# A change to a kernel

A Trainium2 kernel in raw Bass. Each change is traced through the code before it is run; then its result is given, and at the end why.

## The inputs

From the reference program:

~~~python
kernel_name = 'mk_seq_preln_d1_jaxref_r4_5e5b03'
~~~

The reference program's inputs, by name, type and shape:

~~~text
L0_attn_hidden_states: float32 [2, 2048, 256]
L0_attn_Wq: float32 [256, 256]
L0_attn_bq: float32 [256]
L0_attn_Wk: float32 [256, 256]
L0_attn_bk: float32 [256]
L0_attn_Wv: float32 [256, 256]
L0_attn_bv: float32 [256]
L0_attn_Wo: float32 [768, 256]
L0_attn_bo: float32 [256]
L0_attn_Wg: float32 [256, 3]
L0_attn_bg: float32 [3]
L0_attn_Wc: float32 [1024, 256]
L0_attn_bc: float32 [256]
L0_attn_Ws: float32 [256, 1]
L0_attn_bs: float32 [1]
L0_ffn_ln1_w: float32 [256]
L0_ffn_ln2_w: float32 [256]
L0_ffn_wqkv: float32 [384, 256]
L0_ffn_wo: float32 [256, 256]
L0_ffn_gate_w: float32 [8, 256]
L0_ffn_w13: float32 [8, 1024, 256]
L0_ffn_w2: float32 [8, 256, 512]
~~~

## The kernel

This version passes the check below. Parts that the changes do not touch are left out, as marked.

~~~python
from contextlib import ExitStack
import concourse.bass as bass
import numpy as np
from concourse import mybir
F32 = mybir.dt.float32
BF16 = mybir.dt.bfloat16
I32 = mybir.dt.int32
U32 = mybir.dt.uint32
ALU = mybir.AluOpType
ACT = mybir.ActivationFunctionType
AX = mybir.AxisListType
P = 128
B, L, H = 2, 2048, 256
C = H // P
T = B * L // P
TB = L // P
# ... lines 17 to 21 left out
SCALE = 0.25
NH, NKV, HD = 16, 4, 16
GRP = NH // NKV
QKVW = (NH + 2 * NKV) * HD
E = 8
FFN = 512
NEG = -1e30
class Names(dict):
    def __getattr__(self, name):
        return self[name]
class Chain:
    def __init__(self, eng, sem, base=0):
        self.eng, self.sem, self.base, self.k = eng, sem, base, 0
# ... lines 35 to 47 left out
def build(nc, x, Wq, bq, Wk, bk, Wv, bv, Wo, bo, Wg, bg, Wc, bc, Ws, bs,
          ln1_w, ln2_w, wqkv, wo, gate_w, w13, w2, cos_t, sin_t, out):
    with ExitStack() as whole:
        def sb(name, shape, dt=F32, ctx=whole):
            return ctx.enter_context(nc.sbuf_tensor(name, shape, dt))
        def ps(name, shape, dt=F32, ctx=whole):
            return ctx.enter_context(nc.psum_tensor(name, shape, dt))
        stage_sems = []
        def sem(name):
            stage_sems.append(nc.alloc_semaphore(name=name))
            return stage_sems[-1]
# ... lines 59 to 63 left out
        ident = sb("ident", [P, P])
        ones = sb("ones", [P, P])
        x1 = sb("x1", [P, T, H])
        halfpow = sb("halfpow", [P, 1])
        x_rows = x.rearrange("b (t p) h -> p (b t) h", p=P)
        with ExitStack() as layer1:
# ... lines 70 to 82 left out
            GS = sb1("GS", [P, T, 4])
# ... lines 84 to 90 left out
    x_rows, x1, base, xnT, ident, ones, GS = v.x_rows, v.x1, v.base, v.xnT, v.ident, v.ones, v.GS
    G = 4
    with ExitStack() as ctx:
        stats = sb("stats", [P, 2, G, 6], F32, ctx)
        mv = sb("mv", [P, 2, G, 2], F32, ctx)
# ... lines 96 to 98 left out
        pT = ps("pT", [P, 2, 2, C, P], F32, ctx)
        pG = ps("pG", [P, 512], F32, ctx)
        x_in = [sem(f"x_in{k}") for k in range(G)]
        w_in, small_in, const0, const1 = sem("w_in"), sem("small_in"), sem("const0"), sem("const1")
# ... lines 103 to 108 left out
            def _(sp):
                def load(i, k):
                    sp.dma_start(x1[:, i * G + k, :], x_rows[:, i * G + k, :]).then_inc(x_in[k], 16)
                for k in range(G):
                    load(0, k)
                with sp.Fori(1, T // G) as i:
                    for k in range(G):
                        sp.wait_ge(x_in[k], 16 * i)
                        load(i, k)
# ... lines 118 to 209 left out
    base, xnT, ident, ones, GS = v.base, v.xnT, v.ident, v.ones, v.GS
# ... lines 211 to 232 left out
                def _(sp):
                    sp.wait_ge(s32_out, 1)
                    for b in range(B):
                        sp.dma_start(srow[b:b + 1, :].rearrange("a (t n) -> a t n", n=P),
                                     S32[b * TB:(b + 1) * TB, :]).then_inc(srow_in, 16)
                    sp.wait_ge(srow_in, 16 * B)
# ... lines 239 to 345 left out
            prob = sb("prob", [P, 2, 512], F32, c3)
# ... lines 347 to 364 left out
                def _(pool):
                    nc.gpsimd.iota(iota_i[:, :], pattern=[[1, P]], base=0, channel_multiplier=0).then_inc(iota_in, 1)
                    pool.wait_ge(iota_in, 1)
                    nc.gpsimd.tensor_copy(iota_f[:, :], iota_i[:, :]).then_inc(iota_done, 1)
                    pool.wait_ge(sel_mm, B)
                    for t in list(range(0, TB * B, CT)):
                        last = nc.gpsimd.tensor_tensor(base[:, t:t + CT, :], base[:, t:t + CT, :],
                                                       v.bo_b[:, :].unsqueeze(1).to_broadcast([P, CT, H]), ALU.add)
                        last.then_inc(bo_in, 1)
# ... lines 374 to 522 left out
def stage4(nc, layer, sb, ps, sem, env):
    v = Names(env)
    base, xnT, ident, GS, x1 = v.base, v.xnT, v.ident, v.GS, v.x1
    HALF = WIN // 2
    TOK = TB * WIN + HALF
    CW = TOK // 3
# ... lines 529 to 535 left out
    with ExitStack() as ctx:
# ... lines 537 to 546 left out
        stats = sb("stats4", [P, 2, 6], F32, ctx)
        mv = sb("mv4", [P, 2, 2], F32, ctx)
# ... lines 549 to 551 left out
        pS = ps("pS4", [P, 2, 512], F32, ctx)
        pPT = ps("pPT4", [P, 512], F32, ctx)
        pO = ps("pO4", [P, 2, 512], F32, ctx)
# ... lines 555 to 558 left out
        with nc.Block() as block:
            @block.gpsimd
            def _(pool):
                nc.gpsimd.memset(block_p[:, :, :], 0.0).then_inc(s.zero4, 1)
                for t in range(T):
                    k = t % 2
                    pool.wait_ge(s.z_mv, t + 1)
                    nc.gpsimd.tensor_scalar(rstd[:, k, 0:1], mv[:, k, 1:2], 0.25, 1e-6, ALU.mult, ALU.add).then_inc(s.pow_in, 1)
                    pool.wait_ge(s.pow_in, t + 1)
                    if t >= 2:
                        pool.wait_ge(s.x1_out, t - 1)
                    nc.gpsimd.tensor_tensor(rstd[:, k, 1:2], rstd[:, k, 0:1], v.halfpow[:, :], ALU.pow).then_inc(s.z_rstd, 1)
# ... lines 571 to 644 left out
            def _(act):
                def projected(n):
                    b, g, w, m = pieces[n]
                    act.wait_ge(s.qk_mm, n + 1)
                    dst = (kT if w else qT)[:, m, b, g * CW:(g + 1) * CW]
                    if w:
                        nc.scalar.activation(dst, pQK[:, n % 2, 0:CW], ACT.Identity, bias=v.bqk[:, 1, m:m + 1]).then_inc(s.qk_out, 1)
                    else:
                        nc.scalar.activation(dst, pQK[:, n % 2, 0:CW], ACT.Identity, bias=bqs[:, m:m + 1],
                                             scale=SCALE).then_inc(s.qk_out, 1)
# ... lines 655 to 683 left out
            def _(dve):
# ... lines 685 to 718 left out
                def norm(t):
# ... lines 720 to 724 left out
                    nc.vector.scalar_tensor_tensor(out=x1[:, t, :], in0=z[:, k, :], scalar=rstd[:, k, 1:2],
                                                   in1=x1[:, t, :], op0=ALU.mult, op1=ALU.add).then_inc(s.x1_out, 1)
                nc.vector.tensor_scalar(bqs[:, :], v.bqk[:, 0, :], SCALE, None, ALU.mult).then_inc(s.bq_in, 1)
                dve.wait_ge(s.wvT_mm, 1)
                nc.vector.tensor_copy(wvT[:, :, :].rearrange("p m h -> p (m h)"), pO[:, 0, :]).then_inc(s.wvT_out, 1)
                dve.wait_ge(s.wvo_mm, 1)
                nc.vector.tensor_copy(wvo[:, :, :].rearrange("p c h -> p (c h)"), pO[:, 1, :]).then_inc(s.wvo_out, 1)
# ... lines 732 to 745 left out
def stages_layer2(nc, whole, sb, ps, sem, env):
    v = Names(env)
    with ExitStack() as late:
        ln2_b = sb("ln2_b", [P, H], F32, late)
        woT = sb("woT", [P, C, H], F32, late)
        gwT = sb("gwT", [P, C, E], F32, late)
        pad_at = sb("pad_at", [P, E], I32, late)
        mv5 = sb("mv5", [P, T, 2], F32, late)
        jrow_i = sb("jrow_i", [P, NTAB], I32, late)
        jrow, ej, before, rowf = (sb(n, [P, NTAB], F32, late) for n in ("jrow", "ej", "before", "rowf"))
        steps = sb("steps", [P, T], F32, late)
        padf, ntile, ends = (sb(n, [P, E], F32, late) for n in ("padf", "ntile", "ends"))
        counts = sb("counts", [P, E], F32, late)
        tile_expert, tile_in = (sb(n, [P, NTAB], I32, late) for n in ("tile_expert", "tile_in"))
        queue = nc.dram_tensor("queue", [E * CAP + P, REC], F32).ap()
# ... lines 761 to 767 stand in the diff
            w2T = sb("w2T", [P, FFN // P, E * H], F32, att)
            stage7(nc, sb, ps, sem, locals(), v)
# ... lines 770 to 942 stand in the diff
ROWS = NPART * HD
CH = L // 512
# ... lines 945 to 948 left out
NG = B * NKV
KSTEPS = [(c, kt) for c in range(CH) for kt in key_order(c)]
STEPS = [(gi, c, kt) for gi in range(NG) for c, kt in KSTEPS]
# ... lines 952 to 957 stand in the diff
    items = []
    for gi in range(NG):
        for c in range(CH):
# ... lines 961 to 965 left out
        at = items.index(("M", k))
# ... lines 967 to 972 left out
def schedule():
    items = background()
    done, total = [], 0
    for item in items:
        total += cost(item)
        done.append(total)
    ends, now = [], 0
    for gi, c, kt in STEPS:
# ... lines 981 to 988 stand in the diff
        while hull and hull[-1][0] == x:
            hull.pop()
# ... lines 991 to 997 stand in the diff
        if x >= hull[-1][0]:
            level = total
# ... lines 1000 to 1004 left out
        at = upto
    assert at == len(items)
    return before, beside
def contexts(s):
    if s >= 1 and STEPS[s - 1][2] == 0 and s > 1:
        return [CH * STEPS[s - 2][0] + STEPS[s - 2][1]]
    return []
class Plan:
# ... lines 1013 to 1018 stand in the diff
        self.bank, self.clear, self.count = {}, {}, {}
        counts = {"copied": 0, "mrow_out": 0, "unit_max": 0, "o_put": 0}
        last = [None] * BANKS
        for n, item in enumerate(order):
            by = {"K": "copied", "Q": "copied", "M": "mrow_out", "U": "unit_max", "O": "o_put"}[item[0]]
# ... lines 1024 to 1027 left out
        for k in range(CH * NG):
            self.units_through[k] = max(self.count[x] for x in order if x[0] == "U" and CH * x[1] + x[3] // 4 == k)
        self.last_unit = {x: CH * x[1] + x[3] // 4 for x in order
# ... lines 1031 to 1039 stand in the diff
        mask_row = sb("mask_row", [P, 512], F32, ctx)
        junk = sb("junk6", [P, 2, 512], BF16, ctx)
        mask_kq = sb("mask_kq", [P, P], BF16, ctx)
        Qt = sb("Qt", [P, TB, GRP, ROWS], BF16, ctx)
        Kt = sb("Kt", [P, TB, ROWS], BF16, ctx)
        rem = sb("rem", [P, 2, TB, GRP * HD], F32, ctx)
        KT = sb("KT", [P, 2, L], BF16, ctx)
        QT = sb("QT", [P, 2, GRP, L], BF16, ctx)
        VV = sb("VV", [P, 2, TB, 32], F32, ctx)
        prob = sb("prob6", [P, 3, GRP, 512], F32, ctx)
        mx = sb("mx", [P, GRP, TB, CH], F32, ctx)
        mneg = sb("mneg", [P, 2, 4, GRP], F32, ctx)
        mrem = sb("mrem", [P, 2, 4, GRP], F32, ctx)
        mpart = sb("mpart", [P, TB, GRP, 3], BF16, ctx)
# ... lines 1054 to 1068 stand in the diff
                now = src if part == 0 else rests[part - 1]
                ch.link(ns.tensor_copy(parts(at[0]), now), apart=True)
                for n in at[1:]:
                    ns.tensor_copy(parts(n), parts(at[0])).then_inc(copied, 1)
                if part < 2:
                    ch.link(ns.tensor_tensor(rests[part], now, parts(at[0]), ALU.subtract), apart=True)
        def split_queries(ns, ch, copied, t0, g, room):
            q = QKV[:, t0:t0 + TB, g * GRP * HD:(g + 1) * GRP * HD].rearrange("p t (h d) -> p t h d", d=HD)
            split(ns, ch, copied, q, lambda n: Qt[:, :, :, n * HD:(n + 1) * HD], PARTS_Q,
                  [r.rearrange("p t (h d) -> p t h d", d=HD) for r in room])
# ... lines 1079 to 1084 stand in the diff
                    sp.wait_ge(s.mrow_out, k + 1)
                    if k >= 2:
                        sp.wait_ge(mrow_in[k % 2], 64 * (k // 2))
                    for h in range(GRP):
                        sp.dma_start(QT[ROWS:ROWS + 3, par, h, cols], mrow[3 * h:3 * h + 3, cols]).then_inc(mrow_in[k % 2], 16)
                for n in range(2):
                    sp.wait_ge(mrow_in[n], 32 * CH * NG)
            @block.gpsimd
            def _(pool):
                nc.gpsimd.memset(mask_row[:, :], 0.0).then_inc(s.zero, 1)
                nc.gpsimd.memset(VV[:, :, :, :], 0.0).then_inc(s.zero, 1)
                nc.gpsimd.tensor_copy(identb[:, :], ident[:, :]).then_inc(s.masks_b, 1)
# ... lines 1097 to 1099 left out
                nc.gpsimd.memset(VV[:, :, :, HD:HD + 1], 1.0).then_inc(s.vv_init, 1)
                nc.gpsimd.memset(maskf[:, :], 0.0).then_inc(s.zero, 1)
                pool.wait_ge(s.zero, 3)
                nc.gpsimd.affine_select(out=maskf[:, :], in_=maskf[:, :], compare_op=ALU.is_ge, fill=NEG, base=0,
# ... lines 1104 to 1111 stand in the diff
                    if gi >= 1:
# ... lines 1113 to 1120 stand in the diff
                def values_in(gi):
                    t0, g = gi // NKV * TB, gi % NKV
# ... lines 1123 to 1125 left out
                    nc.gpsimd.tensor_copy(VV[:, gi % 2, :, 0:HD], QKV[:, t0:t0 + TB, at:at + HD]).then_inc(s.vparts, 1)
                def maxima_parts(k):
                    tiles = slice(4 * (k % CH), 4 * (k % CH) + 4)
                    pool.wait_ge(s.nmax, k + 1)
                    if k >= CH:
                        pool.wait_ge(s.m_mm, k - CH + 1)
# ... lines 1132 to 1134 left out
                    mch.link(nc.gpsimd.tensor_copy(mpart[:, tiles, :, 1], mrem[:, 0]))
                    mch.link(nc.gpsimd.tensor_tensor(mrem[:, 1], mrem[:, 0], mpart[:, tiles, :, 1], ALU.subtract))
# ... lines 1137 to 1153 stand in the diff
                        pe.wait_ge(s[name], count)
                    return plan.bank[item]
                def beside(item):
                    kind = item[0]
                    bank = take(item)
                    if kind == "M":
                        k = item[1]
                        pe.wait_ge(s.mparts, k + 1)
                        for j in range(4):
                            src = mpart[:, 4 * (k % CH) + j, :, :].rearrange("p h a -> p (h a)")
# ... lines 1164 to 1167 left out
                    if kind in "KQ":
                        f = item[-1]
                        if kind == "K" or gi == 0:
                            pe.wait_ge(s.qchain, 10 * gi + 5)
                            pe.wait_ge(s.kparts, 6 * gi + 3)
                        if kind == "Q":
                            pe.wait_ge(s.qchain, 10 * gi + 10)
                            pe.wait_ge(s.kparts, 6 * gi + 6)
                        for j in range(8):
                            t = 8 * f + j
                            src = Kt[:, t, :] if kind == "K" else Qt[:, t, item[2], :]
# ... lines 1179 to 1183 left out
                    if part == 0 and qt % 8 == 0:
                        pe.wait_ge(s.copied, plan.count[("Q", gi, h, qt // 8)])
# ... lines 1186 to 1189 left out
                def pair(n, pr, between):
# ... lines 1191 to 1194 left out
                    if kt == 0 and pr == 0:
                        pe.wait_ge(mrow_in[c % 2], 64 * ((CH * gi + c) // 2) + 64)
                    for hh in range(2):
                        h = 2 * pr + hh
                        p = GRP * n + h
                        if p >= NSC:
                            pe.wait_ge(s.head_exp, p - NSC + 1)
# ... lines 1202 to 1210 left out
                def values(n):
                    gi, c, kt = STEPS[n]
                    lo = max(0, kt - 4 * c) * P
                    pe.wait_ge(s.head_exp, GRP * n + GRP)
                    if kt == 0:
                        if n:
                            pe.wait_ge(s.o_out, CH * gi + c)
# ... lines 1218 to 1223 left out
                def chunk_out(k):
                    pe.wait_ge(s.o_out, k + 1)
                    bank = take(("O", k))
# ... lines 1227 to 1234 stand in the diff
                for n in range(len(STEPS)):
                    extra = plan.beside[n]
# ... lines 1237 to 1253 left out
                        chunk_out(k)
                values(last_step)
# ... lines 1256 to 1262 stand in the diff
                        par = item[1] % 2
                        act.wait_ge(s.turn_mm, plan.count[item])
                        cols = slice(item[-1] * 1024, item[-1] * 1024 + 1024)
                        dst = KT[0:ROWS, par, cols] if item[0] == "K" else QT[0:ROWS, par, item[2], cols]
                        nc.scalar.copy(dst, pMb[bank][0:ROWS, :]).then_inc(s.copied, 1)
                    if item[0] == "M":
                        k = item[1]
                        act.wait_ge(s.m_mm, k + 1)
                        if k >= CH:
# ... lines 1272 to 1279 stand in the diff
                    p = GRP * n + h
                    if n >= 3 and h == 0:
                        act.wait_ge(s.pv, n - 2)
                    act.wait_ge(s.head_mm, p + 1)
                    nc.scalar.activation(prob[:, n % 3, h, lo:512], pS[:, p % NSC, lo:512], ACT.Exp,
                                         scale=SCALE).then_inc(s.head_exp, 1)
                for h in range(GRP):
                    exponential(0, h)
                for n in range(len(STEPS)):
                    extra = plan.beside[n]
                    for place, head in enumerate((0, 1, None, 2, 3)):
                        for x in extra[place * len(extra) // 5:(place + 1) * len(extra) // 5]:
                            beside(x)
                        if n + 1 < len(STEPS) and head is not None:
# ... lines 1294 to 1305 stand in the diff
                dve.sem_inc(s.kparts, 3)
                def beside(item):
# ... lines 1308 to 1310 left out
                    dve.wait_ge(s.unit_mm, plan.count[item])
                    w = unit_width(qt, part)
                    if part == qt // 4:
                        if plan.count[item] <= 2:
                            dve.wait_ge(s.masks, 1)
                        else:
                            dve.wait_ge(s.unit_max, plan.count[item] - 2)
# ... lines 1318 to 1323 left out
                    if item in plan.last_unit:
                        k = plan.last_unit[item]
                        c = k % CH
                        dve.wait_ge(s.unit_max, plan.count[item])
# ... lines 1328 to 1332 left out
                def chunk(k, n):
# ... lines 1334 to 1336 left out
                    nc.vector.tensor_copy(oS[:, :], pO[:, :]).then_inc(s.o_out, 1)
# ... lines 1338 to 1363 left out
NTAB = MAXT + 2
def stage7(nc, sb, ps, sem, env, base_env):
    v, u = Names(env), base_env
    x1, ident, ones, QKV = u.x1, u.ident, u.ones, v.QKV
    w13T, w2T = v.w13T, v.w2T
    G = 4
    NQ = T // G
    LATE = NQ + 3
    R = 4
    RP = 3
# ... lines 1374 to 1376 left out
    with ExitStack() as ctx:
        mv = v.mv5
# ... lines 1379 to 1387 left out
        raw = sb("raw8", [P, R, 512], F32, ctx)
# ... lines 1389 to 1402 left out
        both = sb("both7", [P, 2, G, E], F32, ctx)
# ... lines 1404 to 1410 left out
        pW = ps("pW8", [P, RP, 512], F32, ctx)
# ... lines 1412 to 1418 left out
        raw_in = [sem(f"r_raw_in{k}") for k in range(R)]
# ... lines 1420 to 1424 left out
        with nc.Block() as block:
# ... lines 1426 to 1449 left out
            def _(pool):
                def root1(q):
                    four = slice(G * q, G * q + G)
# ... lines 1453 to 1456 left out
                def root2(q):
                    four = slice(G * q, G * q + G)
# ... lines 1459 to 1464 left out
                def residual(q):
                    pool.wait_ge(s.x2, G * q + G)
                    pool.wait_ge(s.xl, G * q + G)
                    four = slice(G * q, G * q + G)
# ... lines 1469 to 1508 left out
            def _(pe):
# ... lines 1510 to 1516 left out
                def project(i):
                    pe.wait_ge(s.aT_out, i + 1)
                    if i >= 2:
                        pe.wait_ge(s.x2, 2 * i - 2)
                    for j in range(2):
                        for c in range(C):
                            last = nc.tensor.matmul(pX[:, 2 * (i % 2) + j, :], aT[:, i % 2, j, c, :], v.woT[:, c, :],
                                                    start=(c == 0), stop=(c == C - 1))
                        last.then_inc(s.proj, 1)
# ... lines 1526 to 1595 left out
            def _(act):
# ... lines 1597 to 1607 left out
                def normal(q):
# ... lines 1609 to 1612 left out
                    for t in range(G * q, G * q + G):
                        nc.scalar.activation(xl[:, t % G, :], x1[:, t, :], ACT.Identity, bias=mv[:, t, 0:1],
                                             scale=rstd[:, 1, t:t + 1]).then_inc(s.xl, 1)
# ... lines 1616 to 1790 left out
def stage8(nc, sb, ps, sem, env, base_env):
    v, u = Names(env), base_env
    ident = u.ident
    with ExitStack() as ctx:
        w13T, w2T = v.w13T, v.w2T
        with ExitStack() as c2:
            FC = FFN // P
            R = 4
# ... lines 1799 to 1830 left out
                def _(sp):
                    def load(j, k):
                        row = sp.value_load(v.tile_in[0:1, bass.ds(j, 1)], min_val=0, max_val=E * CAP)
                        sp.dma_start(xq[:, k, :], v.queue[bass.ds(row, P), :]).then_inc(xq_in[k], 16)
                    for k in range(R):
                        load(k, k)
                    with sp.Fori(0, MAXT // R - 1) as i:
                        for k in range(R):
                            wait_apart(sp, s.x_T, R * i + k + 1)
                            wait_apart(sp, s.tail_in, R * i + k + 1)
                            load(R * i + k + R, k)
# ... lines 1842 to 1866 left out
                    def turn(j, k, i):
                        pe.wait_ge(xq_in[k], 16 * i + 16)
                        pe.wait_ge(s.x_out, j + 1)
                        for c in range(C):
                            last = nc.tensor.transpose(pX[:, c, :], xq[:, k, c * P:(c + 1) * P], ident[:, :])
                        last.then_inc(s.x_T, 1)
# ... lines 1873 to 1969 left out
        def _(sp):
            out_rows = u.out.rearrange("b l h -> (b l h)").rearrange("(a n) -> a n", a=P)
            acc_rows = v.acc[0:B * L, :].rearrange("l h -> (l h)").rearrange("(a n) -> a n", a=P)
            sp.dma_start(out_rows, acc_rows).then_inc(put, 16)
            sp.wait_ge(put, 16)
# ... lines 1975 to 1980 left out
def kernel(**inputs):
# ... lines 1982 to 1988 left out
    for name, a in arrays.items():
        args.append(nc.dram_tensor(name, a.shape, mybir.dt.from_np(a.dtype), kind="ExternalInput").ap())
    args.append(nc.dram_tensor("out_0_dram", (B, L, H), F32, kind="ExternalOutput").ap())
# ... lines 1992 to 1994 left out
~~~

## The check

Each version is built for the chip and then run in the instruction-level simulator with its race detector on. The run must end, and the outputs must be finite and agree with the reference within bounds. A version can fail by a data race, a semaphore race, a deadlock, NaN or inf, wrong values, a read of memory that it has not written, or a refusal by the build. The simulator fills memory that was never written with NaN and refuses most reads of bytes that still belong to an earlier tile.

## Change 1, to the kernel above

~~~diff
--- before.py
+++ after.py
@@ -761,7 +761,6 @@
         acc = nc.dram_tensor("acc", [B * L + P, H], F32).ap()
         with ExitStack() as att:
             QKV = sb("QKV", [P, T, QKVW], F32, att)
-            stage5(nc, sb, ps, sem, locals(), v)
             stage6(nc, sb, ps, sem, locals(), v)
             v.free_semaphores()
             w13T = sb("w13T", [P, C, E * 2 * FFN], F32, att)
@@ -770,173 +769,6 @@
             v.free_semaphores()
             stage8(nc, sb, ps, sem, locals(), v)
         stage9(nc, sb, ps, sem, locals(), v)
-def stage5(nc, sb, ps, sem, env, base_env):
-    v, u = Names(env), base_env
-    x1, ident, QKV = u.x1, u.ident, v.QKV
-    G = 4
-    NQ = T // G
-    NP = T // 2
-    QK = (NH + NKV) * HD
-    with ExitStack() as ctx:
-        ln1_b = sb("ln1_b", [P, H], F32, ctx)
-        wqkvT = sb("wqkvT", [P, C, QKVW], F32, ctx)
-        raw = sb("raw5", [P, 6, H], F32, ctx)
-        scaled = sb("scaled5", [P, 3, H], F32, ctx)
-        wsum = sb("wsum5", [P, 2, 3], F32, ctx)
-        cosb = sb("cosb", [P, TB, HD // 2], F32, ctx)
-        sinb = sb("sinb", [P, TB, HD // 2], F32, ctx)
-        stats = sb("stats5", [P, T, 6], F32, ctx)
-        mv = v.mv5
-        vare = sb("vare5", [P, T], F32, ctx)
-        rms = sb("rms5", [P, T], F32, ctx)
-        xT = sb("xT5", [P, 2, 2, C, P], F32, ctx)
-        byc = sb("byc5", [P, 2, 2, QK], F32, ctx)
-        bys = sb("bys5", [P, 2, 2, QK], F32, ctx)
-        pT = ps("pT5", [P, 2, 2, C, P], F32, ctx)
-        pQ = ps("pQ5", [P, 4, 512], F32, ctx)
-        pW = ps("pW5", [P, 2, 512], F32, ctx)
-        names = ("raw_in", "small_in", "ln_in", "w_times", "w_mean", "w_ready", "wT_mm", "wT_out", "stats", "mv", "vare",
-                 "rms", "xT_mm", "xT_out", "qkv_mm", "qkv_out")
-        s = Names({n: sem("q_" + n) for n in names})
-        turned, by_cos, by_sin = ([sem(f"q_{n}{k}") for k in range(2)] for n in ("turned", "by_cos", "by_sin"))
-        def rotate(eng, ns, side, n):
-            t = 2 * n + side
-            k = n % 2
-            pos = t % TB
-            eng.wait_ge(s.qkv_out, t + 1)
-            if n >= 2:
-                eng.wait_ge(turned[side], n - 1)
-            src = QKV[:, t, 0:QK].rearrange("p (n d) -> p n d", d=8)
-            for done, dst, table in ((by_cos, byc, cosb), (by_sin, bys, sinb)):
-                ns.tensor_tensor(dst[:, side, k, :].rearrange("p (n d) -> p n d", d=8), src,
-                                 table[:, pos, :].unsqueeze(1).to_broadcast([P, QK // 8, 8]),
-                                 ALU.mult).then_inc(done[side], 1)
-            eng.wait_ge(by_cos[side], n + 1)
-            eng.wait_ge(by_sin[side], n + 1)
-            o = QKV[:, t, 0:QK].rearrange("p (n a d) -> p n a d", a=2, d=8)
-            yc, ys = (y[:, side, k, :].rearrange("p (n a d) -> p n a d", a=2, d=8) for y in (byc, bys))
-            ns.tensor_tensor(o[:, :, 0, :], yc[:, :, 0, :], ys[:, :, 1, :], ALU.subtract)
-            ns.tensor_tensor(o[:, :, 1, :], yc[:, :, 1, :], ys[:, :, 0, :], ALU.add).then_inc(turned[side], 1)
-        with nc.Block() as block:
-            @block.sync
-            def _(sp):
-                sp.dma_start(ln1_b[:, :], u.ln1_w.partition_broadcast(P)).then_inc(s.ln_in, 16)
-                sp.dma_start(raw[:, 0:3, :], u.wqkv.rearrange("(t p) h -> p t h", p=P)).then_inc(s.raw_in, 16)
-                sp.dma_start(raw[:, 3:5, :], u.wo.rearrange("(t p) h -> p t h", p=P)).then_inc(s.raw_in, 16)
-                sp.dma_start(raw[0:E, 5, :], u.gate_w).then_inc(s.raw_in, 16)
-                sp.dma_start(v.ln2_b[:, :], u.ln2_w.partition_broadcast(P)).then_inc(s.small_in, 16)
-                sp.dma_start(cosb[:, :, :], u.cos_t.rearrange("(t p) n -> p t n", p=P)).then_inc(s.small_in, 16)
-                sp.dma_start(sinb[:, :, :], u.sin_t.rearrange("(t p) n -> p t n", p=P)).then_inc(s.small_in, 16)
-            @block.tensor
-            def _(pe):
-                def turn(i):
-                    if i >= 2:
-                        pe.wait_ge(s.xT_out, i - 1)
-                    for j in range(2):
-                        for c in range(C):
-                            last = nc.tensor.transpose(pT[:, i % 2, j, c, :], x1[:, 2 * i + j, c * P:(c + 1) * P],
-                                                       ident[:, :])
-                    last.then_inc(s.xT_mm, 1)
-                def project(i):
-                    pe.wait_ge(s.xT_out, i + 1)
-                    for j in range(2):
-                        t = 2 * i + j
-                        if t >= 4:
-                            pe.wait_ge(s.qkv_out, t - 3)
-                        for c in range(C):
-                            last = nc.tensor.matmul(pQ[:, t % 4, 0:QKVW], xT[:, i % 2, j, c, :], wqkvT[:, c, :],
-                                                    start=(c == 0), stop=(c == C - 1))
-                        last.then_inc(s.qkv_mm, 1)
-                turn(0)
-                turn(1)
-                pe.wait_ge(s.raw_in, 48)
-                for n in range(6):
-                    rows = E if n == 5 else P
-                    if n < 3:
-                        pe.wait_ge(s.w_ready, n + 1)
-                    src = scaled[:, n, :] if n < 3 else raw[0:rows, n, :]
-                    for c in range(C):
-                        k = 2 * n + c
-                        if k >= 2:
-                            pe.wait_ge(s.wT_out, k - 1)
-                        nc.tensor.transpose(pW[:, k % 2, 0:rows], src[:, c * P:(c + 1) * P],
-                                            ident[0:rows, 0:rows]).then_inc(s.wT_mm, 1)
-                pe.wait_ge(s.wT_out, 12)
-                for i in range(NP):
-                    project(i)
-                    if i + 2 < NP:
-                        turn(i + 2)
-            @block.scalar
-            def _(act):
-                def turned_out(i):
-                    act.wait_ge(s.xT_mm, i + 1)
-                    if i >= 2:
-                        act.wait_ge(s.qkv_mm, 2 * i - 2)
-                    nc.scalar.copy(xT[:, i % 2], pT[:, i % 2]).then_inc(s.xT_out, 1)
-                def projected(t):
-                    act.wait_ge(s.rms, t // G + 1)
-                    act.wait_ge(s.qkv_mm, t + 1)
-                    nc.scalar.activation(QKV[:, t, :], pQ[:, t % 4, 0:QKVW], ACT.Copy,
-                                         scale=rms[:, t:t + 1]).then_inc(s.qkv_out, 1)
-                turned_out(0)
-                turned_out(1)
-                for i in range(NP):
-                    projected(2 * i)
-                    projected(2 * i + 1)
-                    if i + 2 < NP:
-                        turned_out(i + 2)
-            @block.gpsimd
-            def _(pool):
-                def root(q):
-                    four = slice(G * q, G * q + G)
-                    pool.wait_ge(s.mv, G * q + G)
-                    nc.gpsimd.tensor_scalar(vare[:, four], mv[:, four, 1], 1.0 + 1e-5, 1e-10, ALU.mult,
-                                            ALU.add).then_inc(s.vare, 1)
-                    pool.wait_ge(s.vare, q + 1)
-                    nc.gpsimd.tensor_tensor(rms[:, four], vare[:, four], u.halfpow[:, :].to_broadcast([P, G]),
-                                            ALU.pow).then_inc(s.rms, 1)
-                root(0)
-                root(1)
-                pool.wait_ge(s.small_in, 48)
-                for n in range(NP):
-                    rotate(pool, nc.gpsimd, 1, n)
-                    if n % 2 == 0 and n // 2 + 2 < NQ:
-                        root(n // 2 + 2)
-            @block.vector
-            def _(dve):
-                def moments(q):
-                    for t in range(G * q, G * q + G):
-                        nc.vector.bn_stats(stats[:, t, :], x1[:, t, :]).then_inc(s.stats, 1)
-                    for t in range(G * q, G * q + G):
-                        dve.wait_ge(s.stats, t + 1)
-                        nc.vector.bn_aggr(mv[:, t, :], stats[:, t, :]).then_inc(s.mv, 1)
-                moments(0)
-                dve.wait_ge(s.ln_in, 16)
-                dve.wait_ge(s.raw_in, 48)
-                for n in range(3):
-                    nc.vector.tensor_tensor_reduce(scaled[:, n, :], raw[:, n, :], ln1_b[:, :], 1.0, 0.0, ALU.mult, ALU.add,
-                                                   wsum[:, 0, n:n + 1]).then_inc(s.w_times, 1)
-                dve.wait_ge(s.w_times, 3)
-                nc.vector.tensor_scalar(wsum[:, 1, :], wsum[:, 0, :], 1.0 / H, None, ALU.mult).then_inc(s.w_mean, 1)
-                dve.wait_ge(s.w_mean, 1)
-                for n in range(3):
-                    nc.vector.tensor_scalar(scaled[:, n, :], scaled[:, n, :], wsum[:, 1, n:n + 1], None,
-                                            ALU.subtract).then_inc(s.w_ready, 1)
-                k = 0
-                for n in range(6):
-                    for c in range(C):
-                        dve.wait_ge(s.wT_mm, k + 1)
-                        rows = E if n == 5 else P
-                        dst = (wqkvT[:, c, n * P:(n + 1) * P] if n < 3 else v.woT[:, c, (n - 3) * P:(n - 2) * P]
-                               if n < 5 else v.gwT[:, c, :])
-                        nc.vector.tensor_copy(dst, pW[:, k % 2, 0:rows]).then_inc(s.wT_out, 1)
-                        k += 1
-                moments(1)
-                dve.wait_ge(s.small_in, 48)
-                for n in range(NP):
-                    rotate(dve, nc.vector, 0, n)
-                    if n % 2 == 0 and n // 2 + 2 < NQ:
-                        moments(n // 2 + 2)
 PARTS_Q = (0, 0, 1, 1, 0, 2)
 PARTS_K = (0, 1, 0, 1, 2, 0)
 NPART = len(PARTS_Q)
@@ -952,6 +784,7 @@
 BANKS = 4
 NSC = 3
 LEAD = 4
+NP = T // 2
 def first_step(k):
     return len(KSTEPS) * (k // CH) + KSTEPS.index((k % CH, 0))
 def background():
@@ -981,8 +814,8 @@
         now += 512 - max(0, kt - 4 * c) * P + 64
         ends.append(now)
     through = [done[items.index(("M", k))] for k in range(CH * NG)]
-    points = [(0.0, through[0])]
-    for k in range(1, CH * NG):
+    points = [(0.0, through[1])]
+    for k in range(2, CH * NG):
         points.append((float(ends[max(0, first_step(k) - LEAD)]), through[k]))
     hull = []
     for x, y in points:
@@ -991,7 +824,7 @@
         while len(hull) >= 2 and (hull[-1][1] - hull[-2][1]) * (x - hull[-2][0]) <= (y - hull[-2][1]) * (hull[-1][0] - hull[-2][0]):
             hull.pop()
         hull.append((x, y))
-    before = [x for x, d in zip(items, done) if d <= through[0]]
+    before = [x for x, d in zip(items, done) if d <= through[1]]
     beside, at = [], len(before)
     for x in ends:
         upto = at
@@ -1013,6 +846,14 @@
     def __init__(self):
         self.before, self.beside = schedule()
         order = list(self.before)
+        units = self.before[1 + GRP:]
+        self.front = [("P", i) for i in range(NP // 2, NP // 2 + 3)] + self.before[:1 + GRP]
+        late = [("P", i) for i in range(NP // 2 + 3, NP)]
+        for n, item in enumerate(units):
+            if late and n % (len(units) // (NP // 2 - 2)) == 0:
+                self.front.append(late.pop(0))
+            self.front.append(item)
+        assert not late
         for s in range(len(STEPS)):
             order += self.beside[s] + [("O", k) for k in contexts(s)]
         order.append(("O", CH * NG - 1))
@@ -1031,9 +872,12 @@
                           if x[0] == "U" and self.count[x] == self.units_through[CH * x[1] + x[3] // 4]}
 def stage6(nc, sb, ps, sem, env, base_env):
     v, u = Names(env), base_env
-    QKV, ident = v.QKV, u.ident
+    x1, QKV, ident, mv = u.x1, v.QKV, u.ident, v.mv5
     plan = Plan()
     NS_ = len(KSTEPS)
+    G = 4
+    NQ = T // G
+    QK = (NH + NKV) * HD
     with ExitStack() as ctx:
         identb = sb("identb", [P, P], BF16, ctx)
         maskf = sb("maskf", [P, P], F32, ctx)
@@ -1054,15 +898,47 @@
         mrow = sb("mrow", [GRP * 3, L], BF16, ctx)
         oS = sb("oS", [P, 512], F32, ctx)
         den = sb("den", [P, 4, GRP], F32, ctx)
+        wqkvT = sb("wqkvT", [P, C, QKVW], F32, ctx)
+        cosb = sb("cosb", [P, TB, HD // 2], F32, ctx)
+        sinb = sb("sinb", [P, TB, HD // 2], F32, ctx)
+        stats = sb("stats5", [P, T, 6], F32, ctx)
+        vare = sb("vare5", [P, T], F32, ctx)
+        rms = sb("rms5", [P, T], F32, ctx)
+        wsum = sb("wsum5", [P, 2, 3], F32, ctx)
+        byc_pool = sb("byc_pool", [P, QK], F32, ctx)
+        bys_pool = sb("bys_pool", [P, QK], F32, ctx)
+        room = prob[:, :, :, :].rearrange("p r a n -> p (r a n)")
+        xT = room[:, 0:1024].rearrange("p (i j c n) -> p i j c n", i=2, j=2, c=C)
+        byc_dve, bys_dve = room[:, 1024:1024 + QK], room[:, 1024 + QK:1024 + 2 * QK]
+        scaled = room[:, 2048:2048 + 3 * H].rearrange("p (n h) -> p n h", n=3)
+        raw = room[:, 3072:3072 + 6 * H].rearrange("p (n h) -> p n h", n=6)
+        ln1_b = room[:, 4608:4608 + H]
         pS = ps("pS6", [P, NSC, 512], F32, ctx)
         pO = ps("pO6", [P, 512], F32, ctx)
         pM = ps("pM6", [P, BANKS, 512], F32, ctx)
         pMb = [pM[:, k, :].bitcast(BF16) for k in range(BANKS)]
+        pT = pO[:, :].rearrange("p (j c n) -> p j c n", j=2, c=C)
         names = ("zero", "masks", "masks_b", "kparts", "vparts", "turn_mm", "copied", "unit_mm", "unit_max", "nmax",
                  "mparts", "m_mm", "mrow_out", "head_mm", "head_exp", "pv", "o_out", "o_mm", "den_out", "o_put",
                  "vv_init", "ones_in", "qchain", "mchain", "first_chain", "first_copied")
         s = Names({n: sem("c_" + n) for n in names})
+        fnames = ("raw_in", "small_in", "ln_in", "w_times", "w_mean", "w_ready", "wT_mm", "wT_out", "stats", "mv", "vare",
+                  "rms", "xT_mm", "xT_out", "qkv_mm", "qkv_out", "turned_dve", "turned_pool", "by_dve", "by_pool")
+        f = Names({n: sem("q_" + n) for n in fnames})
         mrow_in = [sem(f"c_mrow_in{n}") for n in range(2)]
+        def rotate(eng, ns, t, nth, byc, bys, by, turned):
+            eng.wait_ge(f.qkv_out, t + 1)
+            if nth:
+                eng.wait_ge(turned, nth)
+            src = QKV[:, t, 0:QK].rearrange("p (n d) -> p n d", d=8)
+            for dst, table in ((byc, cosb), (bys, sinb)):
+                ns.tensor_tensor(dst.rearrange("p (n d) -> p n d", d=8), src,
+                                 table[:, t % TB, :].unsqueeze(1).to_broadcast([P, QK // 8, 8]), ALU.mult).then_inc(by, 1)
+            eng.wait_ge(by, 2 * nth + 2)
+            o = QKV[:, t, 0:QK].rearrange("p (n a d) -> p n a d", a=2, d=8)
+            yc, ys = (y.rearrange("p (n a d) -> p n a d", a=2, d=8) for y in (byc, bys))
+            ns.tensor_tensor(o[:, :, 0, :], yc[:, :, 0, :], ys[:, :, 1, :], ALU.subtract)
+            ns.tensor_tensor(o[:, :, 1, :], yc[:, :, 1, :], ys[:, :, 0, :], ALU.add).then_inc(turned, 1)
         def split(ns, ch, copied, src, parts, slots, rests):
             for part in range(3):
                 at = [n for n in range(NPART) if slots[n] == part]
@@ -1079,6 +955,13 @@
         with nc.Block() as block:
             @block.sync
             def _(sp):
+                sp.dma_start(ln1_b, u.ln1_w.partition_broadcast(P)).then_inc(f.ln_in, 16)
+                sp.dma_start(raw[:, 0:3, :], u.wqkv.rearrange("(t p) h -> p t h", p=P)).then_inc(f.raw_in, 16)
+                sp.dma_start(raw[:, 3:5, :], u.wo.rearrange("(t p) h -> p t h", p=P)).then_inc(f.raw_in, 16)
+                sp.dma_start(raw[0:E, 5, :], u.gate_w).then_inc(f.raw_in, 16)
+                sp.dma_start(v.ln2_b[:, :], u.ln2_w.partition_broadcast(P)).then_inc(f.small_in, 16)
+                sp.dma_start(cosb[:, :, :], u.cos_t.rearrange("(t p) n -> p t n", p=P)).then_inc(f.small_in, 16)
+                sp.dma_start(sinb[:, :, :], u.sin_t.rearrange("(t p) n -> p t n", p=P)).then_inc(f.small_in, 16)
                 sp.wait_ge(s.ones_in, 1)
                 for k in range(CH * NG):
                     par, cols = (k // CH) % 2, slice(512 * (k % CH), 512 * (k % CH) + 512)
@@ -1104,8 +987,32 @@
                                         pattern=[[1, P]], channel_multiplier=-1).then_inc(s.masks, 1)
                 pool.wait_ge(s.masks, 2)
                 nc.gpsimd.tensor_copy(mask_kq[:, :], maskf[:, :]).then_inc(s.masks_b, 1)
+                pool.wait_ge(s.masks_b, 2)
+                nc.gpsimd.memset(KT[ROWS:ROWS + 3, :, :], 1.0).then_inc(s.ones_in, 1)
                 pool.wait_ge(s.vv_init, 1)
                 ch = Chain(pool, s.qchain)
+                def root(q):
+                    four = slice(G * q, G * q + G)
+                    pool.wait_ge(f.mv, G * q + G)
+                    nc.gpsimd.tensor_scalar(vare[:, four], mv[:, four, 1], 1.0 + 1e-5, 1e-10, ALU.mult,
+                                            ALU.add).then_inc(f.vare, 1)
+                    pool.wait_ge(f.vare, q + 1)
+                    nc.gpsimd.tensor_tensor(rms[:, four], vare[:, four], u.halfpow[:, :].to_broadcast([P, G]),
+                                            ALU.pow).then_inc(f.rms, 1)
+                def turn(t):
+                    nth = t // 2 if t < TB else t - TB // 2
+                    rotate(pool, nc.gpsimd, t, nth, byc_pool[:, :], bys_pool[:, :], f.by_pool, f.turned_pool)
+                root(0)
+                root(1)
+                pool.wait_ge(f.small_in, 48)
+                for n in range(TB // 2):
+                    turn(2 * n + 1)
+                    if n % 2 == 0:
+                        root(n // 2 + 2)
+                root(6)
+                root(7)
+                pool.wait_ge(f.turned_dve, TB // 2)
+                pool.wait_ge(f.turned_pool, TB // 2)
                 mch = Chain(pool, s.mchain)
                 def prepare(gi):
                     t0, g = gi // NKV * TB, gi % NKV
@@ -1113,8 +1020,9 @@
                         pool.wait_ge(s.turn_mm, 10 * gi)
                     ch.at(10 * gi)
                     k = QKV[:, t0:t0 + TB, NH * HD + g * HD:NH * HD + (g + 1) * HD]
-                    split(nc.gpsimd, ch, s.kparts, k, lambda n: Kt[:, :, n * HD:(n + 1) * HD], PARTS_K,
-                          [rem[:, r, :, 0:HD] for r in range(2)])
+                    rests = [rem[:, r, :, 0:HD] if gi else oS[:, r * TB * HD:(r + 1) * TB * HD].rearrange(
+                        "p (t d) -> p t d", d=HD) for r in range(2)]
+                    split(nc.gpsimd, ch, s.kparts, k, lambda n: Kt[:, :, n * HD:(n + 1) * HD], PARTS_K, rests)
                     if gi >= 1:
                         split_queries(nc.gpsimd, ch, s.kparts, t0, g, [rem[:, r] for r in range(2)])
                         assert ch.k == 10
@@ -1137,17 +1045,47 @@
                     nc.gpsimd.tensor_copy(mpart[:, tiles, :, 2], mrem[:, 1]).then_inc(s.mparts, 1)
                 prepare(0)
                 values_in(0)
+                later = list(range(TB, T))
                 for k in range(CH * NG):
                     maxima_parts(k)
                     gi = k // CH + 1
                     if k % CH == 1 and gi < NG:
+                        if gi == NKV:
+                            pool.wait_ge(f.turned_pool, TB // 2 + TB)
+                        if gi == 1:
+                            pool.wait_ge(s.first_copied, 3)
+                            pool.wait_ge(s.first_chain, 5)
                         prepare(gi)
                     if k % CH == 3 and gi < NG:
                         values_in(gi)
+                    if k >= 1:
+                        for t in later[:2]:
+                            turn(t)
+                        del later[:2]
+                assert not later
             @block.tensor
             def _(pe):
-                pe.wait_ge(s.masks_b, 2)
-                pe.wait_ge(s.ones_in, 1)
+                def turn(i):
+                    if i:
+                        pe.wait_ge(f.xT_out, i)
+                    for j in range(2):
+                        for c in range(C):
+                            last = nc.tensor.transpose(pT[:, j, c, :], x1[:, 2 * i + j, c * P:(c + 1) * P], ident[:, :])
+                    last.then_inc(f.xT_mm, 1)
+                def project(i):
+                    pe.wait_ge(f.xT_out, i + 1)
+                    for j in range(2):
+                        t = 2 * i + j
+                        if t >= NSC:
+                            pe.wait_ge(f.qkv_out, t - NSC + 1)
+                        for c in range(C):
+                            last = nc.tensor.matmul(pS[:, t % NSC, 0:QKVW], xT[:, i % 2, j, c, :], wqkvT[:, c, :],
+                                                    start=(c == 0), stop=(c == C - 1))
+                        last.then_inc(f.qkv_mm, 1)
+                def projected_pair(i):
+                    if i + 1 < NP:
+                        turn(i + 1)
+                    project(i)
                 def take(item):
                     if plan.clear[item] is not None:
                         name, count = plan.clear[item]
@@ -1227,8 +1165,31 @@
                     for j in range(4):
                         last = nc.tensor.transpose(pM[:, bank, j * P:(j + 1) * P], oS[:, j * P:(j + 1) * P], ident[:, :])
                     last.then_inc(s.o_mm, 1)
-                for item in plan.before:
-                    beside(item)
+                turn(0)
+                pe.wait_ge(f.raw_in, 48)
+                for n in range(6):
+                    rows = E if n == 5 else P
+                    if n < 3:
+                        pe.wait_ge(f.w_ready, n + 1)
+                    src = scaled[:, n, :] if n < 3 else raw[0:rows, n, :]
+                    for c in range(C):
+                        k = 2 * n + c
+                        if k >= 2:
+                            pe.wait_ge(f.wT_out, k - 1)
+                        nc.tensor.transpose(pM[:, k % 2, 0:rows], src[:, c * P:(c + 1) * P],
+                                            ident[0:rows, 0:rows]).then_inc(f.wT_mm, 1)
+                pe.wait_ge(f.wT_out, 12)
+                for i in range(NP // 2):
+                    projected_pair(i)
+                pe.wait_ge(s.masks_b, 2)
+                pe.wait_ge(s.ones_in, 1)
+                for item in plan.front:
+                    if item[0] == "P":
+                        projected_pair(item[1])
+                    else:
+                        beside(item)
+                pe.wait_ge(f.qkv_out, T)
+                pe.wait_ge(f.xT_out, NP)
                 pair(0, 0, lambda: None)
                 pair(0, 1, lambda: None)
                 last_step = len(STEPS) - 1
@@ -1256,7 +1217,6 @@
                 chunk_out(CH * NG - 1)
             @block.scalar
             def _(act):
-                act.wait_ge(s.vv_init, 1)
                 def beside(item):
                     bank = plan.bank[item]
                     if item[0] in "KQ":
@@ -1272,8 +1232,30 @@
                             act.wait_ge(mrow_in[k % 2], 64 * ((k - CH) // 2) + 64)
                         cols = slice(512 * (k % CH), 512 * (k % CH) + 512)
                         nc.scalar.copy(mrow[:, cols], pMb[bank][0:3 * GRP, 0:512]).then_inc(s.mrow_out, 1)
-                for item in plan.before:
-                    beside(item)
+                def turned_out(i):
+                    act.wait_ge(f.xT_mm, i + 1)
+                    if i >= 2:
+                        act.wait_ge(f.qkv_mm, 2 * i - 2)
+                    nc.scalar.copy(xT[:, i % 2], pT[:, :, :, :]).then_inc(f.xT_out, 1)
+                def projected(t):
+                    act.wait_ge(f.rms, t // G + 1)
+                    act.wait_ge(f.qkv_mm, t + 1)
+                    nc.scalar.activation(QKV[:, t, :], pS[:, t % NSC, 0:QKVW], ACT.Copy,
+                                         scale=rms[:, t:t + 1]).then_inc(f.qkv_out, 1)
+                def projected_pair(i):
+                    if i + 1 < NP:
+                        turned_out(i + 1)
+                    projected(2 * i)
+                    projected(2 * i + 1)
+                turned_out(0)
+                for i in range(NP // 2):
+                    projected_pair(i)
+                act.wait_ge(s.vv_init, 1)
+                for item in plan.front:
+                    if item[0] == "P":
+                        projected_pair(item[1])
+                    else:
+                        beside(item)
                 def exponential(n, h):
                     gi, c, kt = STEPS[n]
                     lo = max(0, kt - 4 * c) * P
@@ -1294,12 +1276,47 @@
                             exponential(n + 1, head)
             @block.vector
             def _(dve):
-                nc.vector.memset(KT[ROWS:ROWS + 3, :, :], 1.0).then_inc(s.ones_in, 1)
+                def moments(q):
+                    for t in range(G * q, G * q + G):
+                        nc.vector.bn_stats(stats[:, t, :], x1[:, t, :]).then_inc(f.stats, 1)
+                    for t in range(G * q, G * q + G):
+                        dve.wait_ge(f.stats, t + 1)
+                        nc.vector.bn_aggr(mv[:, t, :], stats[:, t, :]).then_inc(f.mv, 1)
+                moments(0)
+                dve.wait_ge(f.ln_in, 16)
+                dve.wait_ge(f.raw_in, 48)
+                for n in range(3):
+                    nc.vector.tensor_tensor_reduce(scaled[:, n, :], raw[:, n, :], ln1_b, 1.0, 0.0, ALU.mult, ALU.add,
+                                                   wsum[:, 0, n:n + 1]).then_inc(f.w_times, 1)
+                dve.wait_ge(f.w_times, 3)
+                nc.vector.tensor_scalar(wsum[:, 1, :], wsum[:, 0, :], 1.0 / H, None, ALU.mult).then_inc(f.w_mean, 1)
+                dve.wait_ge(f.w_mean, 1)
+                for n in range(3):
+                    nc.vector.tensor_scalar(scaled[:, n, :], scaled[:, n, :], wsum[:, 1, n:n + 1], None,
+                                            ALU.subtract).then_inc(f.w_ready, 1)
+                k = 0
+                for n in range(6):
+                    for c in range(C):
+                        dve.wait_ge(f.wT_mm, k + 1)
+                        rows = E if n == 5 else P
+                        dst = (wqkvT[:, c, n * P:(n + 1) * P] if n < 3 else v.woT[:, c, (n - 3) * P:(n - 2) * P]
+                               if n < 5 else v.gwT[:, c, :])
+                        nc.vector.tensor_copy(dst, pM[:, k % 2, 0:rows]).then_inc(f.wT_out, 1)
+                        k += 1
+                moments(1)
+                dve.wait_ge(f.small_in, 48)
+                for n in range(TB // 2):
+                    rotate(dve, nc.vector, 2 * n, n, byc_dve, bys_dve, f.by_dve, f.turned_dve)
+                    if n % 2 == 0:
+                        moments(n // 2 + 2)
+                moments(6)
+                moments(7)
+                dve.wait_ge(f.turned_dve, TB // 2)
+                dve.wait_ge(f.turned_pool, TB // 2)
                 first = Chain(dve, s.first_chain)
-                spare = prob[:, 0:2, :, :].rearrange("p r a n -> p r (a n)")
-                split_queries(nc.vector, first, s.first_copied, 0, 0,
-                              [spare[:, r, 0:TB * GRP * HD].rearrange("p (t n) -> p t n", t=TB) for r in range(2)])
+                split_queries(nc.vector, first, s.first_copied, 0, 0, [rem[:, r] for r in range(2)])
                 dve.wait_ge(s.first_copied, 3)
+                assert first.k == 5
                 dve.wait_ge(s.qchain, 5)
                 dve.wait_ge(s.kparts, 3)
                 dve.sem_inc(s.qchain, 5)
~~~

### Trace

1. Hunks in order.
- The `stage5` call and body go, with 22 semaphores and PSUM `pT`, `pQ`, `pW`.
- `NP = 16` becomes global.
- `schedule`: `before` now runs through `("M", 1)`; the hull starts at `through[1]`.
- `Plan.front` interleaves `("P", 8..15)` with `before`.
- `stage6` gains SBUF tiles; `xT`, `byc_dve`, `bys_dve`, `scaled`, `raw`, `ln1_b` alias `prob`; `pT` aliases `pO`; 20 semaphores `f.*`; `rotate` with one `by` counter.
- SP: seven loads.
- Pool: the `KT[96:99]` memset, `root`, `turn`; group 0 rests in `oS`; later `turn(16..31)`.
- PE: weight transposes into `pM` banks 0/1, projections into `pS[t % 3]`.
- ACT: `turned_out`, `projected`, moved `vv_init` wait.
- DVE: moments, weights, even rotations, first split into `rem`.

2. Space. PSUM stays 3 + 1 + 4 = 8 banks. SBUF per partition: old `stage6` tiles 106,176 B, `QKV` 49,152, `x1` with constants 33,796, `late` about 5,800, new tiles 3072 + 1024 + 768 + 256 + 24 + 2560 = 7,704. The total is near 202,600 B. The Trainium skill, "SBUF — State Buffer", gives about 208 KiB usable, which leaves roughly 10 KB. Semaphores drop by two, since the old ones also lived until `free_semaphores()`.

3. Aliases in `room` (6144 floats): `xT` 0–1024, `byc_dve` 1024–1344, `bys_dve` 1344–1664, `scaled` 2048–2816, `raw` 3072–4608, `ln1_b` 4608–4864. No two overlap. `raw[:, 5]` is written and read on rows `0:E` only.

4. Can the first exponential overwrite a live alias? It waits on `head_mm` 1, and `pair(0, 0)` follows `pe.wait_ge(f.qkv_out, T)`, so every matmul reading `xT` has finished. `raw`, `scaled`, `ln1_b` were consumed before `wT_out` 12. The DVE rotations end at `dve.wait_ge(f.turned_dve, TB // 2)`, ahead of `sem_inc(s.qchain, 5)`, which PE needs for its Q items in `front`. Each alias is retired in time.

5. Single-bank `pT`. `turn(i)` waits `xT_out >= i`, the copy of pair i−1 out of that bank. PE order: turn 0, weights, turn 1, project 0, turn 2, project 1. ACT order: out 0, out 1, proj 0, 1, out 2, proj 2, 3. `turned_out(2)` waits `qkv_mm >= 2`, project 0 done with `xT` slot 0. Last trip: i = 15 has no `turn(16)`, `xT_out` ends at 16 = NP, which PE awaits before `values(0)` can write `pO`.

6. `pS` ring. t = 3 waits `qkv_out >= 1` (bank 0, tile 0 read); t = 5 waits 3, and ACT reaches proj 2 after out 2, which needs only turn 2 and project 0, both earlier on PE. t = 31 waits 29, freeing bank 1 from tile 28. The 384 columns fit one bank. No cycle and no shared bank.

7. `pM` banks 0/1: k ≥ 2 waits `wT_out >= k − 1`, and `pe.wait_ge(f.wT_out, 12)` precedes both the projections and the first K item, whose `clear` may be `None`. That wait covers the handover.

8. Statistics. `projected(t)` needs `rms >= t // 4 + 1`. Pool gives root 2 after turn(1), root 3 after turn(5), root 4 after turn(9), root 5 after turn(13), then 6, 7. Root 3 serves t = 12 and depends on projected tiles only up to 5; root 5 serves t = 20. DVE moments match at n = 0, 2, 4, 6. `rms` reaches 8 and `mv` 32, so all of `mv5` is written for `stage7`.

9. `rotate` counts. DVE: nth 0..7, `turned_dve` ends at 8. Pool: t = 1..15 odd give nth 0..7, t = 16 gives 8, t = 31 gives 23; total 24 = `TB // 2 + TB`. `by` gains two per call and is awaited at `2 * nth + 2`; the next pair is issued only after `turned >= nth`, so exactly those two increments meet the wait. The subtract carries no increment; does `turned` cover it? It precedes the add in the same queue on the same partitions. The Trainium skill, "GPSIMD Engine Reference", warns of stale reads where a different core wrote the partitions; here each core keeps its own 16, and readers wait on the add's completion.

10. Readers of `QKV`. `prepare(0)` and the DVE split follow waits on both `turned` counters at 8. `values_in(0)` follows turn(15), which waited `qkv_out >= 16`. `later` empties over k = 1..8. `prepare(4)` comes at k = 13 behind `turned_pool >= 24`, and turn(31) waited `qkv_out >= 32`, which also covers `values_in(4)`. Batch 1 tiles are disjoint from what groups 0–3 touch.

11. Swapped scratch. Pool's group 0 rests are `oS[0:256]` and `oS[256:512]`, each written by a subtract before the next part reads it. The last reader is link 5; DVE runs `wait_ge(s.qchain, 5)` before `chunk` copies into `oS`. DVE's split uses `rem` with shape [16, 64], matching the old views. Pool next writes `rem` in `prepare(1)`, behind `first_copied >= 3` and `first_chain >= 5`. `PARTS_Q` gives three copies plus two subtracts as links, so `first.k == 5`, and 2 + 1 + 0 = 3 extra copies. The body of `Chain.link` is left out.

12. Moved waits. The `KT[ROWS:ROWS + 3]` memset starts at partition 96 in SBUF, legal for Pool; SP and PE still wait on `ones_in`. `masks_b` 2 is reached by two earlier Pool copies. PE's moved waits stand before `front`; the work ahead of them uses fp32 `ident` only.

13. `front`. Most of `background()` is left out. By the unit tests printed, chunk 0 has 16 units and chunk 1 has 32, so `len(units) // 6` is at least 8 and the five late pairs land by the fifth multiple; `assert not late` holds. The order of `before` is kept, so banks and counts stand. The first K waits `qchain >= 5`, from `prepare(0)`, which needs tiles 0–15 only. `("M", 1)` needs `mparts >= 2`; Pool runs `maxima_parts(1)` before `prepare(1)` blocks on `turn_mm >= 10`. No P item waits on a later Pool `turn`, so no cycle forms.

14. Names. `f = item[-1]` is local to PE's `beside`, which uses no `f.*`; the enclosing function still sees the semaphores.

15. Weighing. No fault follows from the printed lines. The riskiest new access is the exponential writing `prob` over `xT` and the scores reusing `pS`, closed by `pe.wait_ge(f.qkv_out, T)`; next is Pool's reuse of `rem`, closed by `pool.wait_ge(s.first_chain, 5)`. The remaining risk is the SBUF margin and the omitted schedule lines. The version should pass.

Verdict before the run: it passes the check (chance of passing: 77 in 100).

### Result

The version failed with a data race.

~~~text
RaceCondition: Serialization hazard (Pool instruction with Q7 core 0 writing SBUF partitions 96-111 then Pool instruction with Q7 core 6 writing SBUF partitions 96-111): the earlier instruction is Pool instruction #125 and engine Pool is only synchronized with Pool instructions through #124 when the current instruction issues; two Q7 cores both reading, or both writing, the same 16 SBUF partitions at the same time can corrupt data and hang the Pool engine (seen on trn2 hardware). Make the Pool engine wait for the earlier instruction's completion before it issues the current one.
Earlier instruction:
I-3347 :  PL Memset wait:S[c_masks_b]>=2 out=[dt.bfloat16@KT_set+393216:[[4096, 3], [1, 4096]]] mode=Const constant=16256  update:S[c_ones_in]++1
Current instruction:
I-3350 :  PL TensorScalarPtr wait:S[q_mv]>=4 out=[dt.float32@vare5_set:[[32, 128], [1, 4]]] in=[dt.float32@mv5_set+1:[[64, 128], [2, 4]], 1.00001, 0.0000000001] op0=AluOpType.mult reverse0=False op1=AluOpType.add reverse1=False apply_transpose=False is_tensor_scalar_addr=False is_scalar_tensor_tensor=False is_tensor_tensor_scan=False negate_second_output=False  update:S[q_vare]++1
~~~

## Trying a fix

The message names Pool #125, the new `memset` of `KT[ROWS:ROWS + 3]`, as the earlier instruction, and the `tensor_scalar` of `root(0)` into `vare` as the current one. `ROWS` is 96. Cores are counted from the operand's start partition, so core 0 writes 96-111 for the memset; `vare` starts at 0, so core 6 writes 96-111 there. Pool then waits on `vv_init` and `mv`, neither raised by the memset, so it is synchronized only through #124. The change set this off by moving the memset from DVE to Pool. Pool must wait for the memset's own `ones_in` before any full-width instruction. A wait directly after it covers `root`, `turn` and everything later. The wait on `masks_b` already guards the memset's front. No other printed Pool operand in `stage6` starts off partition 0.

~~~diff
--- before.py
+++ after.py
@@ -990,4 +990,5 @@
                 pool.wait_ge(s.masks_b, 2)
                 nc.gpsimd.memset(KT[ROWS:ROWS + 3, :, :], 1.0).then_inc(s.ones_in, 1)
+                pool.wait_ge(s.ones_in, 1)
                 pool.wait_ge(s.vv_init, 1)
                 ch = Chain(pool, s.qchain)
~~~

The memset raises `ones_in` to 1 on completion, so Pool's wait ends after core 0 has written 96-111 and before core 6 may start there. The memset needs only `masks_b` 2, from earlier Pool copies, so no cycle forms. `ones_in` has no other increment, and the waits of SP and PE still hold. No space is added. The remaining risk is a second fault behind the first, in the `prob` aliases, the `rem` handover or the omitted schedule lines. Chance of passing: 86 in 100.

The patched version passed the check.

The run confirms that Pool's wait on `ones_in` removes the hazard and that no other fault fails the check; the patched version was not run on a chip. It cures the fault and keeps the memset on Pool. Pool gives up only starting `root(0)` while the memset still runs. The wait could equally stand beside `pool.wait_ge(s.vv_init, 1)`. The forecast's "core 0 has written 96-111" is loose in extent: three rows, 96 to 98, are written.

## Why change 1 failed

The deciding rule comes from the message: two Q7 cores must not both write, or both read, the same 16 partitions at once, even for different tensors. The Trainium skill, "GPSIMD Engine Reference", says that consecutive Pool instructions are no barrier between cores. Before the change `nc.vector.memset` wrote these rows, so no Q7 core did. The message reports corruption and hangs seen on trn2; a chip run was not run.

The trace in hindsight. Step 12 visited the line and closed it on legality: "The `KT[ROWS:ROWS + 3]` memset starts at partition 96 in SBUF, legal for Pool; SP and PE still wait on `ones_in`." It checked the readers on other engines, not the next instruction on Pool, and did not ask whether two Pool instructions on different tensors need an order.

The change added `pool.wait_ge(s.masks_b, 2)` directly before the memset, a fence on one side only. Such a one-sided fence was the printed sign to follow.

Step 9's "each core keeps its own 16" concerned full-partition instructions and was not retested for this one. Step 15's "No fault follows from the printed lines" and "The version should pass" are false, since the memset, its lack of a later wait on Pool and the `tensor_scalar` of `root(0)` are all printed. Its "The remaining risk is the SBUF margin and the omitted schedule lines" leaves the Pool memset out. The patched version passed with the waits of steps 4, 9 and 11 unchanged, and those steps hold. Step 2's figure for `late` and step 13's unit counts rest on lines left out.

To carry over. The cores are counted from each operand's start partition, so two Pool instructions whose operands start at different partitions, as this memset at 96 and `vare` at 0, can reach the same 16 partitions through different cores. Where both write there or both read there, whichever tensors they touch and whichever of the two comes first, check that Pool has waited for the earlier one's completion before it issues the later one. A read of what a different core wrote needs such a wait too.
